# A change to a kernel

A Trainium2 kernel in raw Bass. Each change is traced through the code before it is run; then its result is given, and at the end why.

## The inputs

From the reference program:

~~~python
kernel_name = 'mk_adaln_d2_jaxref_r4_410e2c'
~~~

The reference program's inputs, by name, type and shape:

~~~text
L0_attn_x: float32 [8, 512, 256]
L0_attn_W_qkv: float32 [768, 256]
L0_attn_b_qkv: float32 [768]
L0_attn_W_out: float32 [256, 256]
L0_attn_b_out: float32 [256]
L0_ffn_cn_w1: float32 [256, 256]
L0_ffn_cn_b1: float32 [256]
L0_ffn_cn_w2: float32 [256, 128]
L0_ffn_cn_b2: float32 [128]
L0_ffn_cn_w3: float32 [128, 64]
L0_ffn_cn_b3: float32 [64]
L0_ffn_cn_w4: float32 [64, 1]
L0_ffn_cn_b4: float32 [1]
L0_ffn_gc_w1: float32 [256, 128]
L0_ffn_gc_b1: float32 [128]
L0_ffn_gc_w2: float32 [128, 64]
L0_ffn_gc_b2: float32 [64]
L0_ffn_gc_w3: float32 [64, 1]
L0_ffn_gc_b3: float32 [1]
L0_ffn_adaptive_range: float32 [1]
L0_c: float32 [8, 256]
L0_wmod: float32 [256, 1536]
L1_attn_W_qkv: float32 [3072, 256]
L1_attn_W_out: float32 [256, 512]
L1_ffn_gate_w: float32 [8, 256]
L1_ffn_w1: float32 [8, 256, 1024]
L1_ffn_w2: float32 [8, 1024, 256]
L1_c: float32 [8, 256]
L1_wmod: float32 [256, 1536]
~~~

## The kernel

This version passes the check below. Parts that the changes do not touch are left out, as marked.

~~~python
# ... lines 1 to 8 stand in the diff
P = 128
B, T, D = 8, 512, 256
NT = T // P
KC = D // P
EPS = 1e-5
H0, HD0, LB = 16, 16, 64
NBLK = T // LB
NR = P // 32
H1, HD1 = 8, 64
NHP = H1 // 2
CH1 = H1 * HD1
NU = NHP * NT
# ... lines 21 to 27 stand in the diff
NMOD = 6 * KC
ROWS = [[GA], [GA, GB]]
GROUPS = [(0, 6), (6, 2)]
GROUP_ROWS = [slice(0, 6 * E), slice(64, 64 + 2 * E)]
# ... lines 32 to 39 left out
    for half in range(2):
# ... lines 41 to 50 left out
    for pair in range(NT // 2):
# ... lines 52 to 86 left out
        steps = [("weigh", b, n - 1)] if n >= 1 else []
# ... lines 88 to 104 left out
def tail_chunks(b):
    yield [("x1_load", b, 0)]
    for pair in range(NT // 2):
        yield [("out1", b, pair)]
    yield [("norm_t", b, 0)]
# ... lines 110 to 117 stand in the diff
        yield [("top", group, i)]
# ... lines 119 to 152 stand in the diff
    live = [[g, n, span, 0] for g, n, span in others]
    done = 0.0
    for free, weight, steps in main:
        order += steps
        done += weight
        for x in list(live):
            while x in live and free and x[3] / x[1] * x[2] * total < done:
                x[3] += 1
                chunk = next(x[0], None)
                if chunk is None:
                    live.remove(x)
                else:
                    order += chunk
    while live:
        for x in list(live):
            chunk = next(x[0], None)
            if chunk is None:
                live.remove(x)
            else:
                order += chunk
def late(n, chunks):
    for _ in range(n):
        yield []
    yield from chunks
def all_steps():
    order = [("mod_load", 0, 0), ("x0", 0, 0), ("mod_load", 1, 0), ("silu", 0, 0), ("w0_load", 0, 0), ("norm", 0, 0),
             ("cols", 0, 0), ("rows", 0, 0), ("setup0", 0, 0)]
    first = [c for c in block0_chunks(0)][4:]
    beside = [[("silu", 1, 0)], [("cols", 1, 0)], [("rows", 1, 0)], [("w1_load", 0, 0)]]
    for chunk in first:
# ... lines 183 to 212 stand in the diff
    if step in ("su", "turn"):
        return banks_of(n % NT)
    return PRODUCTS.get(step, 0)
def banks_of(t):
    return 1 if t < 2 else 2
def place_of(t, h):
# ... lines 219 to 235 stand in the diff
    def __call__(self, name, shape, dtype=F32):
        size = 2 if dtype == BF16 else 4
        for n in shape[1:]:
            size *= n
        t = self.nc.alloc_sbuf_tensor_at(name, shape, dtype, offset=self.at)
        self.at += (size + 31) // 32 * 32
        assert self.at <= self.end, (name, self.at, self.end)
        return t
class Norm:
    def __init__(self, sb, name):
        self.stats = sb(name + "_stats", [P, NT, 6])
        self.mv = sb(name + "_mv", [P, NT, 2])
        self.rstd = sb(name + "_rstd", [P, NT])
        self.xn = sb(name + "_xn", [P, NT, D])
class Constants:
    def __init__(self, sb):
        self.ident = sb("ident", [P, P])
        self.identb = sb("identb", [P, P], BF16)
        self.above = sb("above", [P, P], BF16)
# ... lines 255 to 260 stand in the diff
        self.ones = sb("ones", [3, P], BF16)
        self.power = sb("power", [P, NT])
class Modulation:
    def __init__(self, keep, sb, layer, w):
        n = f"m{layer}"
        self.w = w
        self.cols = keep(n + "cols", [P, B, NMOD])
        self.cT = sb(n + "cT", [P, KC, B])
        self.th = sb(n + "th", [P, KC, B])
        self.sil = sb(n + "sil", [P, KC, B])
        self.size = sb(n + "size", [P, B, NMOD])
        self.rows = sb(n + "rows", [B, len(ROWS[layer]) * D])
        self.rsize = sb(n + "rsize", [B, len(ROWS[layer]) * D])
# ... lines 274 to 283 left out
        self.w1 = sb("cw1", [P, KC, D])
        self.w2 = sb("cw2", [P, KC, P])
# ... lines 286 to 288 left out
        self.b1 = sb("cb1", [P, KC])
# ... lines 290 to 303 left out
        self.norm = Norm(sb, "n0")
# ... lines 305 to 321 left out
class Block1:
    def __init__(self, sb):
        self.wout = sb("wout1", [P, NHP, D])
        self.wgate = sb("wgate", [P, KC, E])
        self.x = sb("x1s", [P, NT, D])
        self.ga = sb("ga1", [P, D])
        self.norm = Norm(sb, "n1")
        self.tmp = self.norm.xn[:, 0:2, :]
        self.oT = sb("oT1", [P, NHP, T])
        self.hTt = sb("hT1t", [P, KC, T])
        self.pr = sb("pr1", [P, B, NT, E])
# ... lines 333 to 339 stand in the diff
        self.hT = sb("hT1", [P, KC, T])
        self.vc = sb("vc1", [P, NT, CH1])
        self.setup_at = sb.at
        self.qu, self.ku, self.vu = (sb(n + "1", [P, T]) for n in ("qu", "ku", "vu"))
        self.qc, self.kc = ([sb(f"{n}1{i}", [P, T]) for i in range(2)] for n in ("qc", "kc"))
        w = P * NT * (NT + 1) // 2
        self.look = sb("look", [P, 2, w])
        self.term = sb("term", [P, 2, w])
        self.th = [sb(f"th1{i}", [P, 2, T]) for i in range(2)]
        self.s = [sb(f"s1{i}", [P, 2, T]) for i in range(2)]
        self.pT = sb("pT1", [P, 2, T])
        self.mn = [sb(f"mn1{i}", [P, 2]) for i in range(2)]
# ... lines 352 to 380 stand in the diff
    "x0_in", "ga0_in", "x1_out", "stats", "mv", "rstd", "xn", "mx0", "exp0", "ri0", "x0_mid", "gf_base", "cycle",
    "h_next", "h_gated", "xf",
# ... lines 383 to 400 stand in the diff
        self.const = Constants(low)
        mod_keep = low
# ... lines 403 to 421 stand in the diff
    full, drained, banks = k.full, k.drained, k.banks
    te.wait_ge(s["const_pool"], N_POOL_CONST)
    te.wait_ge(s["const_dve"], 1)
    for step, b, n in k.order:
# ... lines 426 to 726 left out
        elif step == "probs":
            i, nth = at[step, b, n, 0]
            te.wait_ge(drained[i], nth - 1)
            te.wait_ge(s["probs_ready"], b + 1)
# ... lines 731 to 733 left out
        elif step == "pos":
# ... lines 735 to 738 left out
            for t in range(NT):
# ... lines 740 to 815 stand in the diff
    full, drained, banks = k.full, k.drained, k.banks
    scales = [HD1 ** -0.5, 1.0, 0.5, HD1 ** -0.5, -1.0]
    for step, b, n in k.order:
        if step == "silu":
            a.wait_ge(s[f"c_in{b}"], 16)
            a.activation(k.mod[b].th[:, :, :], k.mod[b].cT[:, :, :], ACT.Tanh, scale=0.5).then_inc(s["mod_th"], 1)
# ... lines 822 to 972 left out
        elif step == "sc":
            t, g = n % NT, b * NU + n
            w = (t + 1) * P
            for h in range(2):
                i, nth = at[step, b, n, h]
                a.wait_ge(drained[i], nth)
                a.activation(b1.s[g % 2][:, h, 0:w], b1.s[g % 2][:, h, 0:w], ACT.Exp, bias=b1.mn[g % 2][:, h:h + 1],
                             scale=-1.0, accum_out=b1.sums[g % 2][:, h:h + 1]).then_inc(s["exp"], 1)
        elif step == "o_out":
            a.wait_ge(s["attended"], b * NHP + n + 1)
            a.copy(b1.oT[:, n, :], banks[2][:, :]).then_inc(s["o"], 1)
        elif step == "feat_t":
            cols = k.mod[1].cols
            for c in range(KC):
                i, nth = at[step, b, n, c]
                a.wait_ge(full[i], nth)
                a.activation(b1.hTt[:, c, :], banks[i][:, :], ACT.Identity, bias=cols[:, b, SB + c:SB + c + 1],
                             scale=cols[:, b, CB + c:CB + c + 1]).then_inc(drained[i], 1)
        elif step == "gate":
            i, nth = at[step, b, n, 0]
# ... lines 993 to 1011 stand in the diff
def vector_engine(k):
    v, s, c_, b0, b1, ex, at = k.nc.vector, k.sem, k.const, k.b0, k.b1, k.ex, k.at
    full, drained, banks = k.full, k.drained, k.banks
# ... lines 1015 to 1020 stand in the diff
    def normalise(norm, x, stats, mv, rstd, xn, nth):
        for t in range(NT):
            v.bn_stats(norm.stats[:, t, :], x[:, t, :]).then_inc(stats, 1)
        v.wait_ge(stats, NT * nth)
        for t in range(NT):
            v.bn_aggr(norm.mv[:, t, :], norm.stats[:, t, :]).then_inc(mv, 1)
        v.wait_ge(rstd, 2 * nth)
# ... lines 1028 to 1034 stand in the diff
            v.wait_ge(s[f"c_in{b}"], 16)
            v.wait_ge(s["mod_th"], b + 1)
            v.scalar_tensor_tensor(out=mod.th[:, :, :], in0=mod.th[:, :, :], scalar=1.0, in1=mod.cT[:, :, :],
                                   op0=ALU.add, op1=ALU.mult).then_inc(s["mod_row"], 1)
            n_row += 1
            v.wait_ge(s["mod_row"], n_row)
            v.tensor_scalar(mod.sil[:, :, :], mod.th[:, :, :], 0.5, None, ALU.mult).then_inc(s["mod_sil"], 1)
        elif step == "cols":
            cols, size, done = k.mod[b].cols, k.mod[b].size, s["mod_col"]
# ... lines 1044 to 1263 left out
        elif step == "out1":
# ... lines 1265 to 1273 left out
            v.tensor_tensor(b1.tmp, banks[i][:, :].rearrange("p (i n) -> p i n", i=2),
                            b1.ga[:, :].unsqueeze(1).to_broadcast([P, 2, D]), ALU.mult).then_inc(drained[i], 1)
            v.wait_ge(drained[i], nth)
            xt = b1.x[:, 2 * n:2 * n + 2, :]
            v.tensor_tensor(xt, xt, b1.tmp, ALU.add).then_inc(s["x2_mid"], 1)
# ... lines 1279 to 1281 left out
        elif step == "gate":
            i, nth = at[step, b, n, 0]
            view = banks[i][:, 0:NT * E].rearrange("p (t e) -> p t e", e=E)
            v.wait_ge(full[i], nth)
            v.tensor_reduce(b1.pm[:, :, 0], view, AX.X, ALU.max).then_inc(s["gate_step"], 1)
# ... lines 1287 to 1293 stand in the diff
            v.wait_ge(s["gate_step"], 3 * b + 2)
# ... lines 1295 to 1313 stand in the diff
            v.max(top, src).then_inc(s["top"], 1)
# ... lines 1315 to 1321 stand in the diff
            v.tensor_tensor_scan(rows, left, left, 0.0, ALU.add, ALU.max).then_inc(s["rank"], 1)
            v.wait_ge(s["rank"], 4 * b + 2)
            v.tensor_tensor(rows, rows, left, ALU.mult).then_inc(s["rank"], 1)
            v.wait_ge(s["rank"], 4 * b + 3)
            v.tensor_scalar(rows, rows, -1.0, None, ALU.add).then_inc(s["rank"], 1)
        elif step == "pos":
            first, nb = GROUPS[b]
            i, nth = at[step, b, n, 0]
# ... lines 1330 to 1423 stand in the diff
    done = s["const_pool"]
    def select(out, compare, fill, base, step, n, mult, nth):
        g.wait_ge(done, nth)
        g.affine_select(out=out, in_=out, compare_op=compare, fill=fill, base=base, pattern=[[step, n]],
                        channel_multiplier=mult).then_inc(done, 1)
    g.memset(c_.ident[:, :], 0.0).then_inc(done, 1)
    select(c_.ident[:, :], ALU.not_equal, 1.0, 0, -1, P, 1, 1)
    g.memset(c_.above[:, :], 0.0).then_inc(done, 1)
    select(c_.above[:, :], ALU.is_ge, BIG, 0, -1, P, 1, 3)
    g.memset(c_.fold[:, :], 0.0).then_inc(done, 1)
# ... lines 1434 to 1444 stand in the diff
    def inverse_root(norm, mv, rstd, nth):
        g.wait_ge(mv, NT * nth)
        g.tensor_scalar(norm.rstd[:, :], norm.mv[:, :, 1], EPS, None, ALU.add).then_inc(rstd, 1)
        g.wait_ge(rstd, 2 * nth - 1)
        g.tensor_tensor(norm.rstd[:, :], norm.rstd[:, :], c_.power[:, :], ALU.pow).then_inc(rstd, 1)
    for step, b, n in k.order:
# ... lines 1451 to 1471 left out
        elif step == "term":
# ... lines 1473 to 1477 left out
            g.affine_select(out=diagonal, in_=diagonal, compare_op=ALU.is_ge, fill=0.0, base=0,
                            pattern=[[0, 2], [1, P]], channel_multiplier=-1).then_inc(s["look_ready"], 1)
        elif step == "weigh":
            u = b * NU + n
            w = (n % NT + 1) * P
            g.wait_ge(s["inverse"], u + 1)
# ... lines 1484 to 1515 stand in the diff
                         ).then_inc(s[f"c_in{b}"], 16)
# ... lines 1517 to 1537 left out
        elif step == "fin0":
# ... lines 1539 to 1541 left out
            sp.dma_start(rows_of("x1", b), b0.x[:, :, :]).then_inc(s["x1_out"], 16)
        elif step == "x1_load":
            sp.wait_ge(s["x1_out"], 16 * (b + 1))
            if b == 0:
                sp.wait_ge(s["rows_out1"], 16)
            else:
                sp.wait_ge(s["x2_out"], 16 * b)
                sp.wait_ge(s["xn_t"], NT * b)
            sp.dma_start(b1.x[:, :, :], rows_of("x1", b)).then_inc(s["x1_in"], 16)
# ... lines 1551 to 1557 stand in the diff
            i, nth = at[step, b, n, 0]
            sp.wait_ge(drained[i], nth)
# ... lines 1560 to 1613 stand in the diff
    scalar_engine(k)
# ... lines 1615 to 1634 left out
~~~

## The check

Each version is built for the chip and then run in the instruction-level simulator with its race detector on. The run must end, and the outputs must be finite and agree with the reference within bounds. A version can fail by a data race, a semaphore race, a deadlock, NaN or inf, wrong values, a read of memory that it has not written, or a refusal by the build. The simulator fills memory that was never written with NaN and refuses most reads of bytes that still belong to an earlier tile.

## Change 1, to the kernel above

~~~diff
--- before.py
+++ after.py
@@ -1,8 +1,10 @@
+from itertools import chain
 import concourse.bass as bass
 from concourse import mybir
 F32 = mybir.dt.float32
 BF16 = mybir.dt.bfloat16
 I32 = mybir.dt.int32
+U32 = mybir.dt.uint32
 ALU = mybir.AluOpType
 ACT = mybir.ActivationFunctionType
 AX = mybir.AxisListType
@@ -21,7 +23,8 @@
 E, F = 8, 1024
 FC = F // P
 CAP = 2 * T // E
-NG = 2 * E
+NQ = B // 2
+FIRST = 4
 BIG = 1e30
 CYCLES = 3
 SA, CA, GA, SB, CB, GB = (KC * i for i in range(6))
@@ -110,8 +113,11 @@
     yield []
     yield [("feat_t", b, 0)]
     yield [("gate", b, 0)]
+    yield []
+    yield [("softmax", b, 0)]
+    yield []
     yield [("probs", b, 0)]
-NTAIL = 8
+NTAIL = 10
 def choose_chunks(group):
     yield []
     for i in range(CAP // 8):
@@ -119,34 +125,47 @@
     yield [("rank", group, 0)]
     yield [("pos", group, 0)]
 NCHOOSE = 19
-def experts_chunks(pair, first):
-    yield [("e_load", pair, 0), ("pick", pair, 0)]
-    if first:
-        yield [("e_weights", pair, 1)]
-    yield [("gather", pair, 0), ("turn_e", pair, 0), ("pick", pair, 1)]
-    for u in range(NG):
-        yield [("hidden", pair, u)]
-        steps = []
-        if u == 2:
-            steps.append(("split", pair, 1))
-        if u == E + 2 and pair + 1 < B // 2:
-            steps.append(("split", pair + 1, 0))
-        if u + 1 < NG:
-            steps.append(("gather", pair, u + 1))
-        yield steps
-        steps = []
-        if u > 0:
-            steps.append(("scatter", pair, u - 1))
-        if u + 1 < NG:
-            steps.append(("turn_e", pair, u + 1))
-        if u + 2 < NG:
-            steps.append(("pick", pair, u + 2))
-        if u - 1 == E - 1:
-            steps.append(("store", pair, 0))
-        yield steps
-        yield [("output", pair, u)]
-    yield [("scatter", pair, NG - 1), ("store", pair, 1)]
-NMOE = 66
+def expert_units():
+    units = []
+    for n in range(E + FIRST):
+        e = n % E
+        if n < FIRST:
+            pairs = range(NQ - 1)
+        elif n < E:
+            pairs = range(NQ)
+        else:
+            pairs = [NQ - 1]
+        units += [(e, q, n) for q in pairs]
+    return units
+UNITS = expert_units()
+NUNIT = len(UNITS)
+LAST_OF = [max(m for m in range(NUNIT) if UNITS[m][2] == n) for n in range(E + FIRST)]
+NBUF = 3
+FIRST_LATE = min(m for m in range(NUNIT) if UNITS[m][1] == NQ - 1)
+def experts_chunks(m):
+    if m == 0:
+        yield [("gb_load", 0, 0)] + [("weights", n, 0) for n in range(NBUF)] + [("pick", 0, 0)]
+        yield [("index", 0, 0), ("fetch", 0, 0), ("pick", 1, 0)]
+        yield [("index", 1, 0), ("fetch", 1, 0), ("pick", 2, 0)]
+        yield []
+        yield []
+        yield [("turn_x", 0, 0)]
+    steps = []
+    if m + 2 < NUNIT:
+        steps += [("index", m + 2, 0), ("fetch", m + 2, 0)]
+    if m + 3 < NUNIT:
+        steps += [("pick", m + 3, 0)]
+    yield steps + [("hidden", m, 0)]
+    yield [("hidden", m, 1)]
+    if m + 1 < NUNIT:
+        yield [("turn_x", m + 1, 0)]
+    yield [("hidden", m, 2)]
+    yield [("hidden", m, 3)]
+    for i in range(2):
+        yield [("output", m, i)]
+    n = UNITS[m][2]
+    if m == LAST_OF[n] and n + NBUF < E + FIRST:
+        yield [("weights", n + NBUF, 0)]
 def interleave(order, main, *others):
     main = list(main)
     total = sum(weight for _, weight, _ in main)
@@ -183,30 +202,29 @@
         order += chunk
         if beside:
             order += beside.pop(0)
+    beside_last = 6
     for b in range(B):
         others = []
         if b + 1 < B:
             others.append((block0_chunks(b + 1), N0, 0.9))
-        if b:
+        else:
+            chunks = [c for m in range(beside_last) for c in experts_chunks(m)]
+            others.append((iter([[]] * 4 + chunks), 4 + len(chunks), 1.0))
+        if b == B - 2:
+            others.append((chain(late(6, tail_chunks(b - 1)), choose_chunks(0)), 6 + NTAIL + NCHOOSE, 0.95))
+        elif b:
             others.append((late(6, tail_chunks(b - 1)), 6 + NTAIL, 0.6))
-        if b == B - 1:
-            order += [("e_weights", 0, 0), ("e_first", 0, 0)]
-            others.append((iter([[], [], [], [("split", 0, 0)]]), 4, 0.2))
-            others.append((choose_chunks(0), NCHOOSE, 0.9))
         interleave(order, attention_chunks(b), *others)
-    def last_choice():
-        yield from tail_chunks(B - 1)
-        yield from choose_chunks(1)
-    order.append(("e_begin", 0, 0))
-    interleave(order, ((True, 1.0, c) for c in experts_chunks(0, True)), (last_choice(), NTAIL + NCHOOSE, 0.6))
-    for pair in range(1, B // 2):
-        for chunk in experts_chunks(pair, False):
+    main = [(True, 1.0, c) for m in range(beside_last, FIRST_LATE - 3) for c in experts_chunks(m)]
+    interleave(order, main, (chain(tail_chunks(B - 1), choose_chunks(1)), NTAIL + NCHOOSE, 0.8))
+    for m in range(FIRST_LATE - 3, NUNIT):
+        for chunk in experts_chunks(m):
             order += chunk
     return order
 PRODUCTS = {"feat": KC, "kq": 2, "v": 1, "sc0": 1, "tp0": 1, "pv0": 1, "fold0": 1, "out0": 1, "gc": 1, "cn1": KC,
             "cn2": 1, "cn3": 1, "cn4": 1, "fin0": NT // 2, "vc": 1, "proj": 1, "look": 2, "term": 2, "sc": 2,
-            "out1": 1, "feat_t": KC, "gate": 1, "probs": 1, "pos": 1, "gather": 1, "turn_e": 1,
-            "hidden": 2, "output": 1, "cols": 1}
+            "out1": 1, "feat_t": KC, "gate": 1, "probs": 1, "pos": 1, "index": 1, "turn_x": 1, "hidden": 1,
+            "output": 1, "cols": 1}
 def products(step, b, n):
     if step == "rows":
         return len(ROWS[b])
@@ -219,17 +237,15 @@
     return (0, h * (t + 1) * P) if t < 2 else (h, 0)
 def psum_places(order):
     at, had = {}, [0] * 8
-    turn = {}
-    experts = False
+    turn = -1
+    banks = (0, 1, 3, 4, 5, 6, 7)
     for step, b, n in order:
-        experts = experts or step == "e_begin"
         for i in range(products(step, b, n)):
-            banks = (4, 5, 6, 7) if experts else (0, 1, 3, 4, 5, 6, 7)
-            turn[banks] = turn.get(banks, -1) + 1
-            bank = banks[turn[banks] % len(banks)]
+            turn += 1
+            bank = banks[turn % len(banks)]
             had[bank] += 1
             at[step, b, n, i] = bank, had[bank]
-    return at, had
+    return at
 class Arena:
     def __init__(self, nc, at, end):
         self.nc, self.at, self.end = nc, (at + 31) // 32 * 32, end
@@ -255,6 +271,8 @@
         self.fold = sb("fold", [P, LB])
         self.iota_i = sb("iota_i", [P, P], I32)
         self.iota = sb("iota", [P, P])
+        self.tok_i = sb("tok_i", [P, 1], I32)
+        self.tile_i = sb("tile_i", [P, B * NT], I32)
         self.parity = sb("parity", [P, 2])
         self.group = sb("group", [P, P // HD0])
         self.sign = sb("sign", [P, 1])
@@ -333,7 +351,10 @@
         self.pm = sb("pm1", [P, NT, 3])
         self.rows = sb("rows", [96 + E, T])
         self.prT = self.rows[96:96 + E, :]
+        self.left = sb("left", [GROUP_ROWS[1].stop, T])
         self.top = sb("top8", [GROUP_ROWS[1].stop, 8])
+        self.rest = sb("rest", [P, NT, E])
+        self.sel = sb("sel", [P, B, NT, E, 5], BF16)
         self.pos = sb("pos", [P, NT, B * E])
         self.attention_at = sb.at
         self.wqkv = sb("wqkv1", [P, KC, 6 * CH1])
@@ -352,29 +373,18 @@
         self.sums = [sb(f"sums{i}", [P, 2]) for i in range(2)]
         self.ri = [sb(f"ri1{i}", [P, 2]) for i in range(2)]
 class Experts:
-    def __init__(self, early, late):
-        self.w1, self.w2 = [], []
-        self.n_early = (early.end - early.at - 3 * 4 * NT * D) // (4 * (KC * F + FC * D))
-        for e in range(E):
-            sb = early if e < self.n_early else late
-            self.w1.append(sb(f"ew1{e}", [P, KC, F]))
-            self.w2.append(sb(f"ew2{e}", [P, FC, D]))
-        sb = late
-        places = (early, late)
-        self.gb = [early(f"gbe{i}", [P, D]) for i in range(2)]
-        self.tokens = [place(f"tokens{i}", [P, 3, NT, D], BF16) for i, place in enumerate(places)]
-        self.probs = [place(f"probs{i}", [P, 3, NT, E], BF16) for i, place in enumerate(places)]
-        self.rest = early("rest", [P, NT, E])
-        self.left = early("left", [GROUP_ROWS[1].stop, T])
-        self.stage = early("stage", [P, NT, D])
-        self.x = sb("xe", [P, NT, D])
-        self.pick = [sb(f"pick{i}", [P, NT, P], BF16) for i in range(2)]
-        self.gate = [sb(f"gate{i}", [P, 1]) for i in range(2)]
-        self.spread = [sb(f"spread{i}", [P, T], BF16) for i in range(2)]
-        self.h2parts = [sb(f"h2p{i}", [P, 3, D], BF16) for i in range(2)]
-        self.xin = [sb(f"xin{i}", [P, KC, P]) for i in range(2)]
-        self.h1 = [sb(f"h1{i}", [P, FC, P]) for i in range(2)]
-        self.h2 = [place(f"h2{i}", [P, D]) for i, place in enumerate(places)]
+    def __init__(self, sb):
+        self.w1 = [sb(f"ew1{i}", [P, KC, F]) for i in range(NBUF)]
+        self.w2 = [sb(f"ew2{i}", [P, FC, D]) for i in range(NBUF)]
+        self.gb = sb("gbe", [P, B, D])
+        self.pick = [sb(f"pick{i}", [P, 2, NT, P], BF16) for i in range(2)]
+        self.rows = [sb(f"xrows{i}", [P, D]) for i in range(4)]
+        self.xin = [sb(f"xin{i}", [P, KC, 2, P]) for i in range(2)]
+        self.h1 = sb("h1", [P, FC, 2 * P])
+        self.y = [sb(f"y{i}", [P, D]) for i in range(3)]
+        self.gate = sb("gates", [P, NUNIT, 2])
+        self.index = sb("indices", [P, NUNIT, 2], U32)
+        self.token = sb("token", [P, 2])
 SEMAPHORES = [
     "const_pool", "const_dve", "w0_in", "w1_in", "setup_dve", "setup_pool",
     "c_in0", "c_in1", "wm_in0", "wm_in1", "mod_th", "mod_sil", "mod_col", "mod_row", "rows_out0", "rows_out1",
@@ -383,18 +393,17 @@
     "look_half", "look_ready", "th", "exp", "inverse", "weighted", "attended", "o",
     "x1_in", "ga1_in", "x2_mid", "x2_out", "xn_out", "stats_t", "mv_t", "rstd_t", "xn_t", "gate_step", "gate_exp",
     "probs_ready", "rows_in", "top", "left", "rank",
-    "xn_in", "gb_in", "x2_in", "split", "picked", "xin_ready", "gate_ready", "spread_ready", "h1_ready", "h2_ready",
-    "parts", "scattered", "y_temp", "y", "out_done",
+    "gb_in", "sel", "picked", "token", "fetched0", "fetched1", "fetched2", "fetched3", "added",
 ]
 class Kit:
     def __init__(self, nc, d):
         self.nc, self.d = nc, d
         self.order = all_steps()
-        self.at, self.had = psum_places(self.order)
+        self.at = psum_places(self.order)
         self.sem = {n: nc.alloc_semaphore(n) for n in SEMAPHORES}
         self.full = [nc.alloc_semaphore(f"full{i}") for i in range(8)]
         self.drained = [nc.alloc_semaphore(f"drained{i}") for i in range(8)]
-        self.expert_in = [nc.alloc_semaphore(f"expert{e}_in") for e in range(E)]
+        self.weights_in = [nc.alloc_semaphore(f"weights_in{i}") for i in range(NBUF)]
         self.banks = [nc.alloc_psum_tensor(f"bank{i}", [P, 512], F32) for i in range(8)]
         end = nc.sbuf_usable_end
         low = Arena(nc, nc.sbuf_base, end)
@@ -403,19 +412,18 @@
         keep_at = low.at
         low.at += 2 * 4 * B * NMOD
         self.b1 = Block1(low)
-        low.at += 4 * T * 2
         middle = low.at
         self.b0 = Block0(low)
         keep = Arena(nc, keep_at, end)
         setup = Arena(nc, self.b1.setup_at, middle)
         self.mod = [Modulation(keep, setup, layer, self.b1.wqkv[:, :, layer * 6 * D:(layer + 1) * 6 * D])
                     for layer in range(2)]
-        self.ex = Experts(Arena(nc, middle, end), Arena(nc, self.b1.attention_at, middle))
+        self.ex = Experts(Arena(nc, middle, end))
 def off(j):
     return P * j * (j + 1) // 2
 def toff(j):
     return P * (j * NT - j * (j - 1) // 2)
-N_POOL_CONST = 16
+N_POOL_CONST = 18
 HALVES = (slice(0, HD1), slice(HD1, 2 * HD1))
 def tensor_engine(k):
     te, s, c_, b0, b1, ex, at = k.nc.tensor, k.sem, k.const, k.b0, k.b1, k.ex, k.at
@@ -740,76 +748,54 @@
                 mm = te.transpose(banks[i][:, t * w:(t + 1) * w], b1.rows[rows, t * P:(t + 1) * P],
                                   c_.ident[rows, rows])
             mm.then_inc(full[i], 1)
-        elif step == "e_begin":
-            te.wait_ge(s["o"], B * NHP)
-            for i in (0, 1, 3):
-                te.wait_ge(drained[i], k.had[i])
-        elif step == "gather":
-            g = b * NG + n
-            which, e = n // E, n % E
-            i, nth = at[step, b, n, 0]
-            te.wait_ge(drained[i], nth - 1)
-            te.wait_ge(s["picked"], NT * (g + 1))
-            if e == 0:
-                te.wait_ge(s["split"], 8 * (2 * b + which + 1))
-            tokens, probs, pick = ex.tokens[which], ex.probs[which], ex.pick[n % 2]
-            for c in range(KC):
+        elif step == "index":
+            e, q, _ = UNITS[b]
+            i, nth = at[step, b, n, 0]
+            te.wait_ge(drained[i], nth - 1)
+            te.wait_ge(s["picked"], 2 * NT * (b + 1))
+            for h in range(2):
+                if e == 0:
+                    te.wait_ge(s["sel"], 4 * (2 * q + h + 1))
                 for t in range(NT):
-                    for part in range(3):
-                        te.matmul(banks[i][:, c * P:(c + 1) * P], tokens[:, part, t, c * P:(c + 1) * P], pick[:, t, :],
-                                  start=(t == 0 and part == 0), stop=(t == NT - 1 and part == 2))
-            for t in range(NT):
-                mm = te.matmul(banks[i][:, D:D + 3], pick[:, t, :], probs[:, :, t, e], start=(t == 0),
-                               stop=(t == NT - 1))
-            mm.then_inc(full[i], 1)
-        elif step == "turn_e":
-            g = b * NG + n
-            i, nth = at[step, b, n, 0]
-            te.wait_ge(drained[i], nth - 1)
-            te.wait_ge(s["picked"], NT * (g + 1))
-            for t in range(NT):
-                mm = te.matmul(banks[i][:, t * P:(t + 1) * P], ex.pick[n % 2][:, t, :], c_.identb[:, :], start=True,
-                               stop=True)
+                    mm = te.matmul(banks[i][:, 5 * h:5 * h + 5], ex.pick[b % 2][:, h, t, :],
+                                   b1.sel[:, 2 * q + h, t, e, :], start=(t == 0), stop=(t == NT - 1))
+            mm.then_inc(full[i], 1)
+        elif step == "turn_x":
+            i, nth = at[step, b, n, 0]
+            te.wait_ge(drained[i], nth - 1)
+            for h in range(2):
+                w = 2 * b + h
+                te.wait_ge(s[f"fetched{w % 4}"], 16 * (w // 4 + 1))
+                for c in range(KC):
+                    mm = te.transpose(banks[i][:, (2 * c + h) * P:(2 * c + h + 1) * P],
+                                      ex.rows[w % 4][:, c * P:(c + 1) * P], c_.ident[:, :])
             mm.then_inc(full[i], 1)
         elif step == "hidden":
-            g, e = b * NG + n, n % E
-            if b == 0 and n < E:
-                te.wait_ge(k.expert_in[e], 32)
-            te.wait_ge(s["xin_ready"], KC * (g + 1))
-            for half in range(2):
-                i, nth = at[step, b, n, half]
-                te.wait_ge(drained[i], nth - 1)
-                for q in range(FC // 2):
-                    f = half * (FC // 2) + q
-                    for kk in range(KC):
-                        mm = te.matmul(banks[i][:, q * P:(q + 1) * P], ex.w1[e][:, kk, f * P:(f + 1) * P],
-                                       ex.xin[n % 2][:, kk, :], start=(kk == 0), stop=(kk == KC - 1))
-                mm.then_inc(full[i], 1)
+            load = UNITS[b][2]
+            w1, xin = ex.w1[load % NBUF], ex.xin[b % 2]
+            if n == 0:
+                te.wait_ge(k.weights_in[load % NBUF], 32 * (load // NBUF + 1))
+                i, nth = at["turn_x", b, 0, 0]
+                te.wait_ge(drained[i], nth)
+            i, nth = at[step, b, n, 0]
+            te.wait_ge(drained[i], nth - 1)
+            for f in range(2):
+                for kk in range(KC):
+                    mm = te.matmul(banks[i][:, f * 2 * P:(f + 1) * 2 * P], w1[:, kk, (2 * n + f) * P:(2 * n + f + 1) * P],
+                                   xin[:, kk, :, :].rearrange("p h s -> p (h s)"), start=(kk == 0),
+                                   stop=(kk == KC - 1))
+            mm.then_inc(full[i], 1)
         elif step == "output":
-            g, e = b * NG + n, n % E
+            w2 = ex.w2[UNITS[b][2] % NBUF]
             i, nth = at[step, b, n, 0]
             te.wait_ge(drained[i], nth - 1)
             for f in range(FC):
-                if f % (FC // 2) == 0:
-                    j, ready = at["hidden", b, n, f // (FC // 2)]
+                if n == 0 and f % 2 == 0:
+                    j, ready = at["hidden", b, f // 2, 0]
                     te.wait_ge(drained[j], ready)
-                mm = te.matmul(banks[i][:, 0:D], ex.h1[n % 2][:, f, :], ex.w2[e][:, f, :], start=(f == 0),
+                mm = te.matmul(banks[i][:, 0:D], ex.h1[:, f, n * P:(n + 1) * P], w2[:, f, :], start=(f == 0),
                                stop=(f == FC - 1))
             mm.then_inc(full[i], 1)
-        elif step == "scatter":
-            g, e, which = b * NG + n, n % E, n // E
-            te.wait_ge(s["parts"], 4 * (g + 1))
-            i, nth = at["turn_e", b, n, 0]
-            te.wait_ge(drained[i], nth)
-            if e == 0 and b > 0:
-                te.wait_ge(s["y_temp"], 2 * (2 * (b - 1) + which + 1))
-            for t in range(NT):
-                acc = banks[2 * which + t // 2]
-                for part in range(3):
-                    mm = te.matmul(acc[:, t % 2 * D:(t % 2 + 1) * D], ex.spread[n % 2][:, t * P:(t + 1) * P],
-                                   ex.h2parts[n % 2][:, part, :], start=(e == 0 and t % 2 == 0 and part == 0),
-                                   stop=(e == E - 1 and t % 2 == 1 and part == 2), skip_group_check=True)
-            mm.then_inc(s["scattered"], 1)
 N_W0 = 21
 def scalar_engine(k):
     a, s, b0, b1, ex, at = k.nc.scalar, k.sem, k.b0, k.b1, k.ex, k.at
@@ -993,19 +979,9 @@
             a.wait_ge(drained[i], nth)
             a.activation(b1.pr[:, b, :, :], b1.pr[:, b, :, :], ACT.Exp).then_inc(s["gate_exp"], 1)
         elif step == "hidden":
-            for half in range(2):
-                i, nth = at[step, b, n, half]
-                a.wait_ge(full[i], nth)
-                a.activation(ex.h1[n % 2][:, half * (FC // 2):(half + 1) * (FC // 2), :],
-                             banks[i][:, :].rearrange("p (f s) -> p f s", s=P), ACT.Gelu).then_inc(drained[i], 1)
-        elif step == "output":
-            g = b * NG + n
             i, nth = at[step, b, n, 0]
             a.wait_ge(full[i], nth)
-            a.wait_ge(s["gate_ready"], g + 1)
-            if g >= 2:
-                a.wait_ge(s["parts"], 4 * (g - 1))
-            a.activation(ex.h2[n % 2][:, :], banks[i][:, 0:D], ACT.Copy, scale=ex.gate[n % 2][:, 0:1]
+            a.activation(ex.h1[:, 2 * n:2 * n + 2, :], banks[i][:, :].rearrange("p (f s) -> p f s", f=2), ACT.Gelu
                          ).then_inc(drained[i], 1)
 N_SETUP = 14
 N_COLS = 10
@@ -1015,6 +991,9 @@
     v.wait_ge(s["const_pool"], N_POOL_CONST)
     v.tensor_copy(c_.identb[:, :], c_.ident[:, :])
     v.tensor_copy(c_.iota[:, :], c_.iota_i[:, :])
+    for b in range(B):
+        v.tensor_copy(b1.sel[:, b, :, :, 3], c_.tok_i[:, 0:1].unsqueeze(2).to_broadcast([P, NT, E]))
+        v.tensor_copy(b1.sel[:, b, :, :, 4], c_.tile_i[:, b * NT:(b + 1) * NT].unsqueeze(2).to_broadcast([P, NT, E]))
     v.tensor_reduce(c_.parity[:, :], c_.group[:, :].rearrange("p (g a) -> p a g", a=2), AX.X, ALU.add
                     ).then_inc(s["const_dve"], 1)
     v.wait_ge(s["const_dve"], 1)
@@ -1028,7 +1007,7 @@
         for t in range(NT):
             v.tensor_scalar(norm.xn[:, t, :], x[:, t, :], norm.mv[:, t, 0:1], norm.rstd[:, t:t + 1], ALU.subtract,
                             ALU.mult).then_inc(xn, 1)
-    n_setup, n_col, n_row, n_rank, n_split = 0, 0, 0, 0, 0
+    n_setup, n_col, n_row = 0, 0, 0
     for step, b, n in k.order:
         if step == "silu":
             mod = k.mod[b]
@@ -1287,7 +1266,7 @@
             v.wait_ge(s["gate_step"], 3 * b + 1)
             v.tensor_tensor(b1.pr[:, b, :, :], view, b1.pm[:, :, 0:1].to_broadcast([P, NT, E]), ALU.subtract
                             ).then_inc(drained[i], 1)
-        elif step == "probs":
+        elif step == "softmax":
             pr = b1.pr[:, b, :, :]
             v.wait_ge(s["gate_exp"], b + 1)
             v.tensor_reduce(b1.pm[:, :, 1], pr, AX.X, ALU.add).then_inc(s["gate_step"], 1)
@@ -1295,19 +1274,17 @@
             v.reciprocal(b1.pm[:, :, 2], b1.pm[:, :, 1]).then_inc(s["gate_step"], 1)
             v.wait_ge(s["gate_step"], 3 * b + 3)
             v.tensor_tensor(pr, pr, b1.pm[:, :, 2:3].to_broadcast([P, NT, E]), ALU.mult).then_inc(s["probs_ready"], 1)
+        elif step == "probs":
             i, nth = at[step, b, n, 0]
             v.wait_ge(full[i], nth)
             if b > 0:
                 v.wait_ge(s["rows_in"], 16 * b)
             v.tensor_copy(b1.prT, banks[i][0:E, :]).then_inc(drained[i], 1)
         elif step == "top":
-            rows, left, top = b1.rows[GROUP_ROWS[b], :], ex.left[GROUP_ROWS[b], :], b1.top[GROUP_ROWS[b], :]
+            rows, left, top = b1.rows[GROUP_ROWS[b], :], b1.left[GROUP_ROWS[b], :], b1.top[GROUP_ROWS[b], :]
             g = b * (CAP // 8) + n
             if n == 0:
                 v.wait_ge(s["rows_in"], 16 * (GROUPS[b][0] + GROUPS[b][1]))
-            if g == 0:
-                i, nth = at["feat", B - 1, 2, KC - 1]
-                v.wait_ge(full[i], nth)
             src = left if n else rows
             if g > 0:
                 v.wait_ge(s["left"], g)
@@ -1315,7 +1292,7 @@
             v.wait_ge(s["top"], g + 1)
             v.match_replace(left, top, src, -1.0).then_inc(s["left"], 1)
         elif step == "rank":
-            rows, left = b1.rows[GROUP_ROWS[b], :], ex.left[GROUP_ROWS[b], :]
+            rows, left = b1.rows[GROUP_ROWS[b], :], b1.left[GROUP_ROWS[b], :]
             v.wait_ge(s["left"], (b + 1) * (CAP // 8))
             v.tensor_scalar(left, left, 0.0, None, ALU.is_lt).then_inc(s["rank"], 1)
             v.wait_ge(s["rank"], 4 * b + 1)
@@ -1330,94 +1307,54 @@
             v.wait_ge(full[i], nth)
             v.tensor_copy(b1.pos[:, :, first * E:(first + nb) * E],
                           banks[i][:, 0:NT * nb * E].rearrange("p (t n) -> p t n", t=NT)).then_inc(drained[i], 1)
-        elif step == "e_begin":
-            v.wait_ge(s["o"], B * NHP)
-        elif step == "split":
-            batch = 2 * b + n
-            v.wait_ge(s["xn_in"], 16 * (batch + 1))
-            v.wait_ge(s["probs_ready"], batch + 1)
-            if batch >= 2:
-                i, nth = at["gather", b - 1, n * E + E - 1, 0]
+        elif step == "pick":
+            e, q, _ = UNITS[b]
+            if b == 0:
+                i, nth = at["feat", B - 1, 2, KC - 1]
                 v.wait_ge(full[i], nth)
-            rest = ex.rest
-            for parts, start, left in ((ex.tokens[n], ex.stage, ex.stage), (ex.probs[n], b1.pr[:, batch, :, :], rest)):
-                for h in range(2):
-                    src = start if h == 0 else left
-                    v.tensor_copy(parts[:, h, :, :], src[:, :, :]).then_inc(s["split"], 1)
-                    n_split += 1
-                    v.wait_ge(s["split"], n_split)
-                    out = parts[:, 2, :, :] if h else left[:, :, :]
-                    v.tensor_tensor(out, src[:, :, :], parts[:, h, :, :], ALU.subtract).then_inc(s["split"], 1)
-                    n_split += 1
-                    v.wait_ge(s["split"], n_split)
-            assert n_split == 8 * (batch + 1)
-        elif step == "pick":
-            g = b * NG + n
-            which, e = n // E, n % E
-            batch = 2 * b + which
-            if b == 0 or (b == 3 and e == 0):
-                group = 0 if batch < GROUPS[1][0] else 1
-                i, nth = at["pos", group, 0, 0]
+                v.wait_ge(s["x1_out"], 16 * B)
+            if b in (0, FIRST_LATE):
+                i, nth = at["pos", 0 if b == 0 else 1, 0, 0]
                 v.wait_ge(drained[i], nth)
-            if g >= 2:
-                i, nth = at["turn_e", (g - 2) // NG, (g - 2) % NG, 0]
+            if b >= 2:
+                i, nth = at["index", b - 2, 0, 0]
                 v.wait_ge(full[i], nth)
-            for t in range(NT):
-                v.tensor_scalar(ex.pick[n % 2][:, t, :], c_.iota[:, :],
-                                b1.pos[:, t, batch * E + e:batch * E + e + 1], None, ALU.is_equal
-                                ).then_inc(s["picked"], 1)
-        elif step == "gather":
-            g = b * NG + n
-            batch = 2 * b + n // E
+            for h in range(2):
+                for t in range(NT):
+                    col = (2 * q + h) * E + e
+                    v.tensor_scalar(ex.pick[b % 2][:, h, t, :], c_.iota[:, :], b1.pos[:, t, col:col + 1], None,
+                                    ALU.is_equal).then_inc(s["picked"], 1)
+        elif step == "index":
+            i, nth = at[step, b, n, 0]
+            v.wait_ge(full[i], nth)
+            view = banks[i][:, 0:10].rearrange("p (h a) -> p h a", h=2)
+            v.tensor_reduce(ex.gate[:, b, :], view[:, :, 0:3], AX.X, ALU.add)
+            v.tensor_reduce(ex.token[:, :], view[:, :, 3:5], AX.X, ALU.add).then_inc(s["token"], 1)
+            v.wait_ge(s["token"], b + 1)
+            v.tensor_copy(ex.index[:, b, :], ex.token[:, :]).then_inc(drained[i], 1)
+        elif step == "turn_x":
+            q = UNITS[b][1]
             cols = k.mod[1].cols
             i, nth = at[step, b, n, 0]
             v.wait_ge(full[i], nth)
-            if g >= 2:
-                j, old = at["hidden", (g - 2) // NG, (g - 2) % NG, 1]
-                v.wait_ge(full[j], old)
-            for c in range(KC):
-                v.tensor_scalar(ex.xin[n % 2][:, c, :], banks[i][:, c * P:(c + 1) * P],
-                                cols[:, batch, CB + c:CB + c + 1], cols[:, batch, SB + c:SB + c + 1], ALU.mult,
-                                ALU.add).then_inc(s["xin_ready"], 1)
-            if g >= 2:
-                j, old = at["output", (g - 2) // NG, (g - 2) % NG, 0]
-                v.wait_ge(drained[j], old)
-            v.tensor_reduce(ex.gate[n % 2][:, :], banks[i][:, D:D + 3], AX.X, ALU.add).then_inc(s["gate_ready"], 1)
-            v.wait_ge(s["gate_ready"], g + 1)
-            v.engine_nop().then_inc(drained[i], 1)
-        elif step == "turn_e":
-            g = b * NG + n
+            for h in range(2):
+                for c in range(KC):
+                    batch = 2 * q + h
+                    done = v.tensor_scalar(ex.xin[b % 2][:, c, h, :], banks[i][:, (2 * c + h) * P:(2 * c + h + 1) * P],
+                                           cols[:, batch, CB + c:CB + c + 1], cols[:, batch, SB + c:SB + c + 1],
+                                           ALU.mult, ALU.add)
+            done.then_inc(drained[i], 1)
+        elif step == "output":
+            q = UNITS[b][1]
+            w = 2 * b + n
+            if w == 0:
+                v.wait_ge(s["gb_in"], 16 * B)
+            if w >= 3:
+                v.wait_ge(s["added"], 16 * (w - 2))
             i, nth = at[step, b, n, 0]
             v.wait_ge(full[i], nth)
-            if g >= 2:
-                v.wait_ge(s["scattered"], g - 1)
-            v.tensor_copy(ex.spread[n % 2][:, :], banks[i][:, :]).then_inc(drained[i], 1)
-        elif step == "output" and b == B // 2 - 1 and n == NG - 1:
-            g = b * NG + n
-            h2, parts = ex.h2[n % 2], ex.h2parts[n % 2]
-            i, nth = at[step, b, n, 0]
-            v.wait_ge(drained[i], nth)
-            v.wait_ge(s["scattered"], g - 1)
-            v.wait_ge(s["parts"], 4 * g)
-            for h in range(2):
-                v.tensor_copy(parts[:, h, :], h2[:, :]).then_inc(s["parts"], 1)
-                v.wait_ge(s["parts"], 4 * g + 2 * h + 1)
-                v.tensor_tensor(parts[:, 2, :] if h else h2[:, :], h2[:, :], parts[:, h, :], ALU.subtract
-                                ).then_inc(s["parts"], 1)
-                v.wait_ge(s["parts"], 4 * g + 2 * h + 2)
-        elif step == "store":
-            batch = 2 * b + n
-            v.wait_ge(s["scattered"], b * NG + n * E + E)
-            v.wait_ge(s["gb_in"], 16 * (batch + 1))
-            v.wait_ge(s["x2_in"], 16 * (batch + 1))
-            v.wait_ge(s["split"], n_split)
-            gb = ex.gb[n][:, :].unsqueeze(1).to_broadcast([P, 2, D])
-            for j in range(2):
-                v.tensor_tensor(ex.stage[:, 2 * j:2 * j + 2, :],
-                                banks[2 * n + j][:, :].rearrange("p (i n) -> p i n", i=2), gb, ALU.mult
-                                ).then_inc(s["y_temp"], 1)
-            v.wait_ge(s["y_temp"], 2 * (batch + 1))
-            v.tensor_tensor(ex.x[:, :, :], ex.x[:, :, :], ex.stage[:, :, :], ALU.add).then_inc(s["y"], 1)
+            v.scalar_tensor_tensor(out=ex.y[w % 3][:, :], in0=banks[i][:, 0:D], scalar=ex.gate[:, b, n:n + 1],
+                                   in1=ex.gb[:, 2 * q + n, :], op0=ALU.mult, op1=ALU.mult).then_inc(drained[i], 1)
 def pool_engine(k):
     g, s, c_, b0, b1, ex, at = k.nc.gpsimd, k.sem, k.const, k.b0, k.b1, k.ex, k.at
     full, drained = k.full, k.drained
@@ -1434,11 +1371,13 @@
     select(c_.fold[:, :], ALU.not_equal, 1.0, 0, -1, LB, 1, 5)
     select(c_.fold[:, :], ALU.not_equal, 1.0, -LB, -1, LB, 1, 6)
     g.iota(c_.iota_i[:, :], pattern=[[1, P]], base=0, channel_multiplier=0).then_inc(done, 1)
+    g.iota(c_.tok_i[:, :], pattern=[[0, 1]], base=0, channel_multiplier=1).then_inc(done, 1)
+    g.iota(c_.tile_i[:, :], pattern=[[P, B * NT]], base=0, channel_multiplier=0).then_inc(done, 1)
     g.memset(c_.group[:, :], float(HD0) ** -0.5).then_inc(done, 1)
-    select(c_.group[:, :], ALU.is_ge, 0.0, 0, -HD0, P // HD0, 1, 9)
-    select(c_.group[:, :], ALU.is_ge, 0.0, HD0 - 1, HD0, P // HD0, -1, 10)
+    select(c_.group[:, :], ALU.is_ge, 0.0, 0, -HD0, P // HD0, 1, 11)
+    select(c_.group[:, :], ALU.is_ge, 0.0, HD0 - 1, HD0, P // HD0, -1, 12)
     g.memset(c_.sign[:, :], 1.0).then_inc(done, 1)
-    select(c_.sign[:, :], ALU.is_ge, -1.0, P // 2 - 1, 0, 1, -1, 12)
+    select(c_.sign[:, :], ALU.is_ge, -1.0, P // 2 - 1, 0, 1, -1, 14)
     g.memset(c_.ones[:, :], 1.0).then_inc(done, 1)
     g.memset(c_.power[:, :], -0.5).then_inc(done, 2)
     g.wait_ge(done, N_POOL_CONST)
@@ -1484,32 +1423,46 @@
             for h in range(2):
                 part = b1.s[u % 2][:, h, 0:w]
                 g.tensor_scalar(part, part, b1.ri[u % 2][:, h:h + 1], None, ALU.mult).then_inc(s["weighted"], 1)
-        elif step == "e_begin":
-            g.wait_ge(s["o"], B * NHP)
-        elif step == "output" and not (b == B // 2 - 1 and n == NG - 1):
-            u = b * NG + n
-            h2, parts = ex.h2[n % 2], ex.h2parts[n % 2]
-            i, nth = at[step, b, n, 0]
+        elif step == "softmax":
+            pr, sel = b1.pr[:, b, :, :], b1.sel[:, b, :, :, :]
+            done = s["sel"]
+            g.wait_ge(s["probs_ready"], b + 1)
+            g.tensor_copy(sel[:, :, :, 0], pr).then_inc(done, 1)
+            g.wait_ge(done, 4 * b + 1)
+            g.tensor_tensor(b1.rest[:, :, :], pr, sel[:, :, :, 0], ALU.subtract).then_inc(done, 1)
+            g.wait_ge(done, 4 * b + 2)
+            g.tensor_copy(sel[:, :, :, 1], b1.rest[:, :, :]).then_inc(done, 1)
+            g.wait_ge(done, 4 * b + 3)
+            g.tensor_tensor(sel[:, :, :, 2], b1.rest[:, :, :], sel[:, :, :, 1], ALU.subtract).then_inc(done, 1)
+        elif step == "fetch":
+            q = UNITS[b][1]
+            i, nth = at["index", b, 0, 0]
             g.wait_ge(drained[i], nth)
-            if u >= 2:
-                g.wait_ge(s["scattered"], u - 1)
-            for h in range(2):
-                g.tensor_copy(parts[:, h, :], h2[:, :]).then_inc(s["parts"], 1)
-                g.wait_ge(s["parts"], 4 * u + 2 * h + 1)
-                g.tensor_tensor(parts[:, 2, :] if h else h2[:, :], h2[:, :], parts[:, h, :], ALU.subtract
-                                ).then_inc(s["parts"], 1)
-                g.wait_ge(s["parts"], 4 * u + 2 * h + 2)
+            for h in range(2):
+                w = 2 * b + h
+                if w < 2 * FIRST_LATE + 2:
+                    g.wait_ge(s["xn_out"], 16 * (2 * q + h + 1))
+                if w >= 4:
+                    i, nth = at["turn_x", (w - 4) // 2, 0, 0]
+                    g.wait_ge(full[i], nth)
+                g.indirect_dma_start(out=ex.rows[w % 4][:, :], out_offset=None, in_=k.d["xn"],
+                                     in_offset=bass.IndirectOffsetOnAxis(ap=ex.index[:, b, h:h + 1], axis=0)
+                                     ).then_inc(s[f"fetched{w % 4}"], 16)
+        elif step == "output":
+            q = UNITS[b][1]
+            w = 2 * b + n
+            i, nth = at[step, b, n, 0]
+            g.wait_ge(drained[i], nth)
+            g.wait_ge(s["x2_out"], 16 * (2 * q + n + 1))
+            if w >= 1:
+                g.wait_ge(s["added"], 16 * w)
+            g.indirect_dma_start(out=k.d["out"], out_offset=bass.IndirectOffsetOnAxis(ap=ex.index[:, b, n:n + 1], axis=0),
+                                 in_=ex.y[w % 3][:, :], in_offset=None, compute_op=ALU.add).then_inc(s["added"], 16)
 def sync_engine(k):
     sp, s, d, b0, b1, ex, at = k.nc.sync, k.sem, k.d, k.b0, k.b1, k.ex, k.at
     full, drained = k.full, k.drained
     def rows_of(name, b):
-        return d[name][b].rearrange("(t p) n -> p t n", p=P)
-    def load_weights(experts):
-        for e in experts:
-            sp.dma_start(ex.w1[e][:, :, :], d["L1_ffn_w1"][e].rearrange("(k p) n -> p k n", p=P)
-                         ).then_inc(k.expert_in[e], 16)
-            sp.dma_start(ex.w2[e][:, :, :], d["L1_ffn_w2"][e].rearrange("(k p) n -> p k n", p=P)
-                         ).then_inc(k.expert_in[e], 16)
+        return d[name][b * T:(b + 1) * T, :].rearrange("(t p) n -> p t n", p=P)
     for step, b, n in k.order:
         if step == "mod_load":
             sp.dma_start(k.mod[b].cT[:, :, :], d[f"cT{b}"].rearrange("(k p) b -> p k b", p=P)
@@ -1551,7 +1504,7 @@
             sp.dma_start(b1.ga[:, :], d["rows1"][b, 0:D].partition_broadcast(P)).then_inc(s["ga1_in"], 16)
         elif step == "norm_t":
             sp.wait_ge(s["x2_mid"], 2 * (b + 1))
-            sp.dma_start(rows_of("x2", b), b1.x[:, :, :]).then_inc(s["x2_out"], 16)
+            sp.dma_start(rows_of("out", b), b1.x[:, :, :]).then_inc(s["x2_out"], 16)
             sp.wait_ge(s["xn_t"], NT * (b + 1))
             sp.dma_start(rows_of("xn", b), b1.norm.xn[:, :, :]).then_inc(s["xn_out"], 16)
         elif step == "probs":
@@ -1560,54 +1513,28 @@
             group = 0 if b < GROUPS[1][0] else 1
             row = GROUP_ROWS[group].start + (b - GROUPS[group][0]) * E
             sp.dma_start(b1.rows[row:row + E, :], b1.prT).then_inc(s["rows_in"], 16)
-        elif step == "e_weights" and n == 0:
+        elif step == "gb_load":
             i, nth = at["feat", B - 1, 2, KC - 1]
             sp.wait_ge(full[i], nth)
             sp.wait_ge(s["x1_out"], 16 * B)
-            sp.wait_ge(s["xn"], 3 * NT * B)
-            load_weights(range(ex.n_early))
-        elif step == "e_first":
-            sp.wait_ge(s["xn_out"], 16)
-            sp.dma_start(ex.stage[:, :, :], rows_of("xn", 0)).then_inc(s["xn_in"], 16)
-        elif step == "e_begin":
-            sp.wait_ge(s["o"], B * NHP)
-        elif step == "e_weights":
-            load_weights(range(ex.n_early, E))
-        elif step == "e_load":
-            first = 2 * b
-            if b == 0:
-                sp.wait_ge(s["split"], 8)
-                sp.wait_ge(s["xn_out"], 32)
-                sp.dma_start(ex.stage[:, :, :], rows_of("xn", 1)).then_inc(s["xn_in"], 16)
-                sp.wait_ge(s["x2_out"], 16)
-                sp.dma_start(ex.x[:, :, :], rows_of("x2", 0)).then_inc(s["x2_in"], 16)
-                sp.dma_start(ex.gb[0][:, :], d["rows1"][0, D:2 * D].partition_broadcast(P)).then_inc(s["gb_in"], 16)
-            else:
-                sp.wait_ge(s["y"], first)
-                sp.wait_ge(s["split"], 8 * (first + 1))
-                sp.dma_start(ex.stage[:, :, :], rows_of("xn", first + 1)).then_inc(s["xn_in"], 16)
-                sp.wait_ge(s["out_done"], 16 * first)
-                sp.dma_start(ex.x[:, :, :], rows_of("x2", first)).then_inc(s["x2_in"], 16)
-                sp.dma_start(ex.gb[0][:, :], d["rows1"][first, D:2 * D].partition_broadcast(P)
+            for batch in range(B):
+                sp.dma_start(ex.gb[:, batch, :], d["rows1"][batch, D:2 * D].partition_broadcast(P)
                              ).then_inc(s["gb_in"], 16)
-        elif step == "store":
-            batch = 2 * b + n
-            sp.wait_ge(s["y"], batch + 1)
-            sp.dma_start(rows_of("out", batch), ex.x[:, :, :]).then_inc(s["out_done"], 16)
-            if n == 0:
-                if batch + 2 < B:
-                    sp.wait_ge(s["xn_out"], 16 * (batch + 3))
-                    sp.dma_start(ex.stage[:, :, :], rows_of("xn", batch + 2)).then_inc(s["xn_in"], 16)
-                sp.wait_ge(s["out_done"], 16 * (batch + 1))
-                sp.wait_ge(s["x2_out"], 16 * (batch + 2))
-                sp.dma_start(ex.x[:, :, :], rows_of("x2", batch + 1)).then_inc(s["x2_in"], 16)
-                sp.dma_start(ex.gb[1][:, :], d["rows1"][batch + 1, D:2 * D].partition_broadcast(P)
-                             ).then_inc(s["gb_in"], 16)
-    sp.wait_ge(s["out_done"], 16 * B)
+        elif step == "weights":
+            if b >= NBUF:
+                i, nth = at["output", LAST_OF[b - NBUF], 1, 0]
+                sp.wait_ge(full[i], nth)
+            e, i = b % E, b % NBUF
+            sp.dma_start(ex.w1[i][:, :, :], d["L1_ffn_w1"][e].rearrange("(k p) n -> p k n", p=P)
+                         ).then_inc(k.weights_in[i], 16)
+            sp.dma_start(ex.w2[i][:, :, :], d["L1_ffn_w2"][e].rearrange("(k p) n -> p k n", p=P)
+                         ).then_inc(k.weights_in[i], 16)
+    sp.wait_ge(s["x2_out"], 16 * B)
+    sp.wait_ge(s["added"], 16 * 2 * NUNIT)
 def program(nc, d):
-    for name, shape in [("rows0", [B, D]), ("rows1", [B, 2 * D]), ("x1", [B, T, D]), ("x2", [B, T, D]),
-                        ("xn", [B, T, D])]:
+    for name, shape in [("rows0", [B, D]), ("rows1", [B, 2 * D]), ("x1", [B * T, D]), ("xn", [B * T, D])]:
         d[name] = nc.dram_tensor(name + "_scratch", shape, F32, kind="Internal").ap()
+    d["out"], d["L0_attn_x"] = (d[name].rearrange("b t n -> (b t) n") for name in ("out", "L0_attn_x"))
     k = Kit(nc, d)
     sync_engine(k)
     pool_engine(k)
~~~

### Trace

1. The hunks, in order.
   - Imports and `U32`; constants `NQ=4`, `FIRST=4`.
   - The tail gains a `softmax` step and `NTAIL=10`.
   - `experts_chunks` becomes per unit, with `UNITS`, `LAST_OF`, `NBUF=3` and `FIRST_LATE`.
   - `all_steps` moves choice 0 to batch 6 and six units to batch 7. `psum_places` rotates seven banks throughout (bank 2 is excluded).
   - Constants gain `tok_i` and `tile_i`; Block1 gains `left`, `rest` and `sel`; Experts is rebuilt at `middle`.
   - Semaphores gain `sel`, `token`, `fetched0..3`, `added` and `weights_in`; `N_POOL_CONST=18`.
   - TensorE gets `index`, `turn_x`, `hidden` and `output`. ScalarE gets the Gelu into `h1`. VectorE gets `softmax`, `pick`, `index`, `turn_x` and `output`. Pool gets the `sel` parts, the gathers and the accumulating scatters.
   - Sync writes x2 straight into `out`, and loads `gb` and the weights. DRAM tensors become flat.

2. Units. n=0..3 gives 3 pairs each, so m=0..11. n=4..7 gives 4 each, so m=12..27. n=8..11 gives q=3 only, so m=28..31. `NUNIT=32`. The first q=3 unit is m=15 with n=4, e=4, so `FIRST_LATE=15`. The unit with q=3 and e=0 is m=28.

3. Pool constant counts. The memsets and selects of ident, above and fold reach 7. The three iotas reach 10 and the group memset 11. The selects wait for 11 and 12, reaching 13. Sign is 14, its select waits for 14 and makes 15, ones is 16, and power adds two for 18. This matches.

4. Values of `sel`. Column 3 holds 0..127, and column 4 holds multiples of 128 up to 3968 = 31*128, which bf16 holds exactly. VectorE writes both before its `const_dve` increment, and TensorE waits for `const_dve` at the start. VectorE's `index` step sums columns 3 and 4 into batch*512+t*128+p, the correct row of the flat `xn` and `out`.

5. PSUM in `index`. The h=0 group (columns 0:5) finishes before h=1 starts at 5:10. The second start clears bits, not data, as the Trainium skill's PSUM page says, so the first sum stays. `hidden` likewise finishes f=0 before f=1, at 256 columns each, 512 in total. No bank overflows.

6. Could `pick` be overwritten early? Pick m=2 waits for `full` of index 0; pick 15 waits for index 13; pick 31 waits for index 29. Each is the previous reader of that slot. Closed.

7. Could `rows`, `xin`, `h1` or `y` be overwritten early?
   - Fetch w=4 waits for turn_x 0, and w=63 waits for turn_x 29, which read slot 59%4=3.
   - turn_x m's `full` comes after TensorE has passed hidden m-2, because matmuls complete in order, so `xin` is free.
   - ScalarE writes `h1` for m only after a hidden matmul that follows output m-1.
   - `y` for w=3 waits for `added` 16, and w=63 for 976, which covers w-3 because the scatters are serialised by `added >= 16*w`.
   
   All close.

8. Weights. Load 3 waits for output of `LAST_OF[0]`=2. TensorE waits for 32*(load//3+1), and each load adds 32. Load 11 goes to slot 2 and wait 128, after loads 2, 5 and 8. The counts agree, and the last consumer frees each slot first.

9. The overlay on Block0. `gb_load` and pick 0 wait for the last `feat` product and for `x1_out` 128. Later expert writes descend from index, or from weights queued behind those sync waits. The removed `xn` wait precedes a transpose whose `full` is still awaited. Block0's full body is left out, so that is as far as the lines show. The experts total 81,440 bytes per partition.

10. DRAM. Fetch waits for `xn_out` of its batch while w<32, and w=30,31 wait for 112 and 128. Scatters wait for `x2_out` of their batch. The slots select 128 distinct tokens in one DMA, so the skill's warning on repeated scatter indices is met, and accumulation runs from GpSimd, as required. All 64 scatters add 1024, the final wait.

11. Who orders TensorE's reads of the probability parts in `sel`? Pool writes them in `softmax`: parts 0, 1 and 2, with four increments per batch. For batch 7 these reach 29, 30, 31 and 32. TensorE has `if e == 0: te.wait_ge(s["sel"], 4 * (2 * q + h + 1))`. For q=0,1,2 this fires at m=0,1,2 with 4 up to 24, so later experts are covered.

12. For q=3 the first reader is index 15, with e=4. The guard is false, so the waits for 28 and 32 happen only at m=28. Index 15 reads `b1.sel[:, 6, t, 4, :]` and `b1.sel[:, 7, t, 4, :]`.

13. Does another chain cover it? Index 15 waits for `picked` 128. Pick 15 waits for pos group 1, which descends from `probs_ready`, the transposes, `rows_in` and the ranking. These are VectorE, TensorE and sync operations. Pool's split is a side branch of `probs_ready`, and nothing on this chain waits for `sel`.

14. Does Pool's queue cover it indirectly? Interleaving places softmax 7, in the tail, before fetch 13 (in the first chunk of unit 11), and TensorE awaits fetch 13 in turn_x before index 15. Pool itself waited for `sel >= 31`, so batch 6 and parts 0 and 1 of batch 7 are ordered. The 32nd operation, `sel[:, :, :, 2] = rest - part1`, is followed only by DMA issues and waits on other semaphores. Their completion is the DMA's, not that of the earlier compute instruction. The Trainium skill's GPSIMD page says completion gates what waits on the instruction's semaphore and that the next Pool instruction is not held back. So the only relation left is queue position, which is no completion order.

15. Weighing. Buffers, counts, index values and accumulation hold. Index 15's read of part 2 of batch 7 has no semaphore path from its writer; the sole `sel` wait for pair 3 arrives at unit 28, thirteen units late. In time the write would land long before the read, so values should be right and no hang is expected, but a race detector that demands an order should report it. The remaining doubt is whether the detector counts Pool's later DMA issues as following the finished write. The forecast is a data race on `sel`.

Verdict before the run: it fails with a data race (chance of passing: 42 in 100).

### Result

The version failed with a data race.

~~~text
RaceCondition: Single-core race (core 0)
READ(sel_78) without proper synchronization with prior op WRITE(sel_78) which is Pool instruction #796, but this READ is only synchronized with Pool instructions through #795.
Prior Instruction I-2222 :  PL TensorTensor wait:S[sel]>=31 out=[dt.bfloat16@sel_78_set+1122:[[1280, 128], [5, 32]]] in=[dt.float32@rest_77_set:[[32, 128], [1, 32]], dt.bfloat16@sel_78_set+1121:[[1280, 128], [5, 32]]] op=AluOpType.subtract  update:S[sel]++1
Current Instruction I-20963 :  PE Matmult out=[dt.float32@bank5_set+5:[[512, 128], [1, 5]]] in=[dt.bfloat16@sel_78_set+1140:[[1280, 128], [1, 5]], dt.bfloat16@pick1_175_set+512:[[1024, 128], [1, 128]]] start_tensor_calc=True stop_tensor_calc=False tile_size=(128, 128) tile_position=(0, 0) 
~~~

## Trying a fix

Steps 12 and 14 found it: the write at 1122 (7*160+2) is part 2 of batch 7, issued after `S[sel]>=31`; the read at 1140 (7*160+4*5) is index 15's, e=4. TensorE must await count 32 at `FIRST_LATE`, pair 3's first reader.

~~~diff
--- before.py
+++ after.py
@@ -755,5 +755,5 @@
             te.wait_ge(s["picked"], 2 * NT * (b + 1))
             for h in range(2):
-                if e == 0:
+                if e == 0 or b == FIRST_LATE:
                     te.wait_ge(s["sel"], 4 * (2 * q + h + 1))
                 for t in range(NT):
~~~

At unit 15, q is 3, so TensorE waits for 28 and 32 before the reads, and every later pair 3 unit follows. `softmax` of batch 7 precedes index 15 in the order and needs nothing from it, so no cycle arises. No count or space changes. `pick` and `fetch` already have `FIRST_LATE` guards, and earlier units raised no report. What remains is a hidden fault in the work that had not yet run when the report came, or in values. Chance of passing: 89 in 100.

The patched version passed the check.

The pass confirms that waits of 28 and 32 at unit 15 suffice in the checker; the patched version was not run on a chip. The patch cures the fault by adding the missing edge. It gives up no part of the change, only the freedom of index 15 to start before the split of batch 7 ends. The wait at unit 28 is now redundant but harmless.

## Why change 1 failed

The deciding rule is the checker's, as its message shows: a read must be ordered after the completed write. The Trainium skill's GPSIMD page agrees that completion gates what waits on the instruction's semaphore and does not hold back the next Pool instruction. Before the change each pair ran its experts from e=0, so the `e == 0` wait on `split` met each batch's first reader. Stale data is improbable in time.

The trace in hindsight. The forecast was right. Steps 12 to 14 decided it, and they hold: the guard false at e=4, the route that bypasses Pool's split, and order that stops short of the 32nd operation. The message settles step 15's doubt whether later Pool DMA issues count as following the write: they do not. Step 9 rested partly on left-out lines (Block0's body). The patched version differs from the failing one in a single guard and passed, so the checker found no fault in either there.

To carry over. When the order of work units changes, list the first reader of each producer's data again and check that a once-only wait guarded by an index still fires there or earlier, or that another wait orders the read after the write; a producer's own intermediate waits do not cover its last write.
